# A change to a kernel

A Trainium2 kernel in raw Bass. Each change is traced through the code before it is run; then its result is given, and at the end why.

## The inputs

From the reference program:

~~~python
kernel_name = 'mk_gnn_resnorm_d2_gnn_r8_bd3a6d'
~~~

The reference program's inputs, by name, type and shape:

~~~text
x: float32 [12500, 32]
src: int32 [400000]
dst: int32 [400000]
edge_attr_2: float32 [400000, 2]
edge_attr_3: float32 [400000, 3]
edge_weight: float32 [400000]
L0_gnn_weight: float32 [9, 32, 32]
L0_gnn_root_w: float32 [32, 32]
L0_gnn_root_b: float32 [32]
L1_gnn_w1: float32 [1, 64]
L1_gnn_b1: float32 [64]
L1_gnn_w2: float32 [64, 384]
L1_gnn_b2: float32 [384]
~~~

## The kernel

This version passes the check below. Parts that the changes do not touch are left out, as marked.

~~~python
from contextlib import ExitStack
import concourse.bass as bass
from concourse import mybir
ALU = mybir.AluOpType
ACT = mybir.ActivationFunctionType
F32 = mybir.dt.float32
I32 = mybir.dt.int32
AX_X = mybir.AxisListType.X
P = 128
EP = 125
N = 12500
E = 400000
C = 32
T = E // EP
G = 5
U = 5
B = T // (G * U)
TPP = 25
PL = T // TPP
WINDOW = 64
NP, NJ = 125, 100
TW = 6
HID = 64
R = 384
MUL = 8
ROW = 96
EPS = 1e-5
SLOTS = 3
CREDIT = U
FULL_0, FULL_1 = (1, 3), (2,)
SLOT = [u % SLOTS for u in range(U)]
AGO = [u - max(w for w in range(u - U, u) if SLOT[w % U] == SLOT[u]) for u in range(U)]
def back(g, u, k):
    return (g, u - k) if u >= k else (g - 1, u - k + U)
def place(g, u):
    return (g, u) if u < U else (g + 1, u - U)
def done(g, u):
    return g * U + (u + 1)
def freed(g, u):
    return g * U + (u - AGO[u] + 1 + CREDIT)
def last_round(g, u):
    return g * U + (u - U + 1 + CREDIT)
def filled(g, u, each):
    same = [w for w in range(U) if SLOT[w] == SLOT[u]]
    return g * (len(same) * each) + (same.index(u) + 1) * each
def build_program(nc, x, src, dst, edge_attr_2, edge_attr_3, edge_weight, weight0, root_w, root_b,
                  w1, b1, w2, b2, out):
    spans_dram = nc.dram_tensor("spans_dram", (PL, TW), F32).ap()
    table_dram = nc.dram_tensor("table_dram", (N, ROW), F32).ap()
    with ExitStack() as whole:
        def sbuf(name, shape, dtype=F32, scope=whole):
            return scope.enter_context(nc.sbuf_tensor(name, shape, dtype))
# ... lines 53 to 69 left out
ROWSPLIT = ((0, 112), (112, NP))
EDGES = G * EP
def unit_edges(array, i, u0, n):
    part = array[bass.ds(i * (U * EDGES) + u0 * EDGES, n * EDGES)]
    return part.rearrange("(u p j) -> p u j", u=n, j=G)
def unit_vectors(array, i, n):
    part = array[bass.ds(i * (U * EDGES), U * EDGES)]
    return part.rearrange("(u p j) c -> p u (j c)", u=U, j=G)
def load_passes(eng, keep):
    return eng.value_load(keep["span_i"][0:1, 0:1], min_val=0, max_val=N - 1) // WINDOW + 1
def start_passes(dve, keep, step, steps):
    dve.tensor_scalar(keep["window"][:, :], keep["iota"][:, :], -float(WINDOW), None, ALU.add)
    dve.tensor_scalar(keep["base_now"][:, :], keep["base_f"][0:1, :], -float(WINDOW), None, ALU.add).then_inc(step, 1)
    dve.wait_ge(step, steps + 1)
    return steps + 1
def next_pass(dve, keep, step, before):
    dve.tensor_scalar(keep["window"][:, :], keep["window"][:, :], float(WINDOW), None, ALU.add)
    dve.tensor_scalar(keep["base_now"][:, :], keep["base_now"][:, :], float(WINDOW), None, ALU.add).then_inc(step, 1)
    dve.wait_ge(step, before + 1)
    dve.tensor_scalar(keep["base_i"][:, :].rearrange("o (b u) -> o b u", u=U),
                      keep["base_now"][:, :].rearrange("o (b w) -> o b w", w=TW)[:, :, 0:U], float(N), None, ALU.min).then_inc(step, 1)
    dve.wait_ge(step, before + 2)
def load_offsets(nc, keep, first, n=U):
    row = keep["base_i"][0:1, bass.ds(first, n)]
    _, values = nc.values_load_multi_w_load_instructions(row, engines=(mybir.EngineType.DVE,), min_val=0, max_val=N,
                                                         skip_runtime_bounds_check_because="first destinations are node numbers, and clamped to N")
    return values
def load_indices(sp, src, idx, idx_landed, half, i):
    u0, n = ((0, 3), (3, 2))[half]
    sp.dma_start(idx[half][0:EP, :, :], unit_edges(src, i, u0, n)).then_inc(idx_landed[half], 16)
def gather_unit(pool, table, idx, rows, width, u, gathers_begun, rows_landed, full):
    pool.sem_inc(gathers_begun, 1)
    for j in range(G):
        n = P if j in full else EP
        pool.indirect_dma_start(out=rows[u][0:n, j, 0:width], out_offset=None, in_=table,
                                in_offset=bass.IndirectOffsetOnAxis(ap=idx[u // 3][0:n, u % 3, j:j + 1], axis=0)
                                ).then_inc(rows_landed[u], 16)
PARTS = ((0, 10), (10, 20), (30, 20), (50, 20), (70, 20), (90, 10))
CHUNKS = len(PARTS)
Q = max(q for _, q in PARTS)
def part_of(nodes, n):
    q0, q = PARTS[n]
    return nodes[0:NP, q0 * C:(q0 + q) * C].rearrange("p (q c) -> p q c", c=C)
def variance(dve, square, var, link):
    link(dve.tensor_reduce(var, square, AX_X, ALU.add))
    return dve.tensor_scalar(var, var, 1.0 / C, EPS, ALU.mult, ALU.add)
def scale(dve, part, var, approx, half, link):
    link(dve.reciprocal(approx, approx))
    link(dve.tensor_tensor(half, approx, var, ALU.mult))
    link(dve.scalar_tensor_tensor(out=half, in0=half, scalar=-0.5, in1=approx, op0=ALU.mult, op1=ALU.mult))
    link(dve.scalar_tensor_tensor(out=var, in0=half, scalar=1.5, in1=approx, op0=ALU.add, op1=ALU.mult))
    return dve.tensor_tensor(part, part, var.unsqueeze(2).to_broadcast(list(part.shape)), ALU.mult)
def spline_layer(nc, keep, x, src, dst, edge_attr_2, edge_attr_3, weight0, root_w, root_b, spans_dram, table_dram):
    acc, rel_t, rho_t, nodes, ident, base_f, idx = (keep[k] for k in ("acc", "rel_t", "rho_t", "nodes", "ident", "base_f", "idx"))
    K = 9 * C
    CH = K // 3
    UG = U * G
    STEPS = 11
    DEEP = U
    ADD_LAG = 2
    FOLDS = ((0, 2), (2, 2), (4, 1))
    FOLD_OF = (0, 0, 1, 1, 2)
    FOLD_AT, COLLECT_AT = (None, 1, 2, None, 0), (0, None, 1, 2, None)
    KF = len(FOLDS)
    HALF = 6400
    with ExitStack() as ctx:
        def sbuf(name, shape, dtype=F32):
            return ctx.enter_context(nc.sbuf_tensor(name, shape, dtype))
        def psum(name, shape):
            return ctx.enter_context(nc.psum_tensor(name, shape, F32))
        def ring(name, shape, dtype=F32, n=SLOTS):
            return [sbuf(f"{name}{k}", shape, dtype) for k in range(n)]
        def sem(name):
            return ctx.enter_context(nc.semaphore(name))
# ... lines 144 to 146 left out
        A, H = G * (K + 1), G * WINDOW
# ... lines 148 to 150 left out
        HALVES = [((n % 2) * WINDOW, (n % 2 + 1) * WINDOW) for n in range(DEEP)]
        sums = sbuf("sums", [CH + 1, 3, U * WINDOW])
        wk = sbuf("wk", [CH + 1, 3, C + 1])
        dst_s = sbuf("dst_s", [EP, U, G], I32)
        pos_s = sbuf("pos_s", [EP, U, G * 2])
        vec_s = sbuf("vec_s", [EP, U, G * 3])
        vec_kept = sbuf("vec_kept", [EP, UG, 3])
        factors = sbuf("factors", [EP, UG, 6])
# ... lines 159 to 163 left out
        bias, ones = sbuf("bias", [1, 4, C]), sbuf("ones", [1, NP])
# ... lines 165 to 187 left out
        idx_landed = [sem("l0_idx_a_landed"), sem("l0_idx_b_landed")]
        gathers_begun, window_ready, stream_landed, drained = sem("l0_gathers_begun"), sem("l0_window_ready"), sem("stream_landed"), sem("drained")
        rows_landed = [sem(f"l0_rows_landed{n}") for n in range(U)]
        basis_ready, spread_ready, hot_ready, near_ready = sem("basis_ready"), sem("spread_ready"), sem("l0_hot_ready"), sem("near_ready")
        summed, sums_ready, msg_ready, added = sem("summed"), sem("sums_ready"), sem("l0_msg_ready"), sem("l0_added")
        flat_ready, folded, folds_begun = sem("flat_ready"), sem("folded"), sem("folds_begun")
        agg_turned, agg_used, centred, squared = sem("agg_turned"), sem("agg_used"), sem("centred"), sem("squared")
# ... lines 195 to 198 left out
        GROUPS = [(n, min(4, (NJ - n) // 4)) for n in range(0, NJ, 16)]
        @block.sync
        def _(sp):
# ... lines 202 to 208 left out
            for q in range(4):
                sp.dma_start(rws[q * C:(q + 1) * C, q * C:(q + 1) * C], root_w).then_inc(rw_landed, 16)
            sp.dma_start(bias[:, :, :], root_b.rearrange("(o p c) -> o p c", o=1, p=1).to_broadcast([1, 4, C])).then_inc(bias_landed, 16)
            for lo, hi in ROWSPLIT:
                sp.dma_start(nodes[lo:hi, :], by_node[lo:hi, :]).then_inc(nodes_landed, 16)
            for c in range(3):
                sp.dma_start(wk[0:CH, c, 0:C], weight0[3 * c:3 * c + 3].rearrange("k i o -> (k i) o")).then_inc(wk_landed, 16)
            def load_streams(i):
                sp.dma_start(dst_s[:, :, :], unit_edges(dst, i, 0, U)).then_inc(stream_landed, 16)
                sp.dma_start(pos_s[:, :, :], unit_vectors(edge_attr_2, i, 2)).then_inc(stream_landed, 16)
                sp.dma_start(vec_s[:, :, :], unit_vectors(edge_attr_3, i, 3)).then_inc(stream_landed, 16)
# ... lines 220 to 227 left out
                def body(i, after):
                    g = p * B + i
                    for h, (u0, u1) in enumerate(((0, 3), (3, U))):
                        for u in range(u0, u1):
                            sp.wait_ge(rows_landed[u], g * (16 * G) + 16 * G)
                        load_indices(sp, src, idx, idx_landed, h, after)
                    sp.wait_ge(prep, g * STEPS + 3)
                    load_streams(after)
# ... lines 236 to 273 left out
        def _(dve):
            steps = [0]
            def link(ins):
                steps[0] += 1
                ins.then_inc(step, 1)
                dve.wait_ge(step, steps[0])
# ... lines 280 to 294 left out
            link(dve.tensor_scalar(mid_b[:, :], mid_b[:, :], 1.0 / C, None, ALU.mult))
            dve.tensor_tensor(bias[:, :, :], bias[:, :, :], mid_b[:, :].unsqueeze(2).to_broadcast([1, 4, C]), ALU.subtract).then_inc(rw_ready, 1)
            dve.wait_ge(dst_landed, 16)
            by_unit = dst_i.rearrange("p (u e) -> p u e", e=EDGES)
# ... lines 299 to 308 left out
            link(dve.tensor_scalar(mid_w[:, :], mid_w[:, :], 1.0 / C, None, ALU.mult))
            dve.tensor_tensor(wk[0:CH, :, 0:C], wk[0:CH, :, 0:C], mid_w[:, :].unsqueeze(2).to_broadcast([CH, 3, C]), ALU.subtract).then_inc(wk_ready, 1)
            dve.wait_ge(base_landed, 16)
            first = base_f[:, :].rearrange("e (b w) -> e b w", w=TW)
# ... lines 313 to 317 left out
            def prepare(g, i):
                def chain(ins, k):
                    ins.then_inc(prep, 1)
                    dve.wait_ge(prep, g * STEPS + k)
                tiles = bass.ds(i * UG, UG)
                rel = rel_t[:, tiles].rearrange("e (u j) -> e u j", j=G)
                pos = pos_s[:, :, :].rearrange("e u (j c) -> e (u j) c", c=2)
                vec = vec_s[:, :, :].rearrange("e u (j c) -> e (u j) c", c=3)
                f = factors[:, :, :].rearrange("e t (c k) -> e t c k", k=3)
# ... lines 327 to 331 left out
                dve.tensor_copy(vec_kept[:, :, :], vec)
                dve.tensor_reduce(length[:, :], square[:, :, :], AX_X, ALU.add)
                chain(dve.tensor_scalar(pos, pos, 2.0, -1.0, ALU.mult, ALU.add), 2)
                dve.tensor_scalar(f[:, :, :, 0], pos, -1.0, 0.0, ALU.mult, ALU.max)
                chain(dve.tensor_scalar(f[:, :, :, 2], pos, 0.0, None, ALU.max), 3)
                chain(dve.tensor_tensor(f[:, :, :, 1], f[:, :, :, 0], f[:, :, :, 2], ALU.add), 4)
                chain(dve.tensor_scalar(f[:, :, :, 1], f[:, :, :, 1], -1.0, 1.0, ALU.mult, ALU.add), 5)
            def directions(g, i):
                def chain(ins, k):
                    ins.then_inc(prep, 1)
                    dve.wait_ge(prep, g * STEPS + k)
                vec = vec_kept[:, :, :]
                rho = rho_t[:, bass.ds(i * UG, UG), :]
                dve.wait_ge(near_ready, g + 1)
                chain(dve.reciprocal(near[:, :], near[:, :]), 6)
                chain(dve.tensor_tensor(fix[:, :], near[:, :], near[:, :], ALU.mult), 7)
# ... lines 348 to 352 left out
            def build(g, i, u):
                s = u
                f = factors[:, u * G:(u + 1) * G, :]
                dve.wait_ge(summed, last_round(g, u))
                dve.tensor_tensor(basis[s].rearrange("e t (a b) -> e t a b", b=3),
                                  f[:, :, 0:3].unsqueeze(3).to_broadcast([EP, G, 3, 3]),
                                  f[:, :, 3:6].unsqueeze(2).to_broadcast([EP, G, 3, 3]), ALU.mult).then_inc(basis_ready, 1)
                dve.tensor_tensor(hot[s][:, :, :], window_ps.unsqueeze(1).to_broadcast([EP, G, WINDOW]),
                                  rel_t[:, bass.ds(i * UG + u * G, G)].unsqueeze(2).to_broadcast([EP, G, WINDOW]), ALU.is_equal
                                  ).then_inc(hot_ready, 1)
                dve.wait_ge(basis_ready, done(g, u))
                dve.wait_ge(rows_landed[u], g * (16 * G) + 16 * G)
                dve.tensor_tensor(spread[s][:, :, 0:K].rearrange("e t (k c) -> e t k c", c=C),
                                  basis[s].unsqueeze(3).to_broadcast([EP, G, 9, C]),
                                  rows[u][0:EP, :, :].unsqueeze(2).to_broadcast([EP, G, 9, C]), ALU.mult).then_inc(spread_ready, 1)
            def add(g, u, offset):
                dve.wait_ge(msg_ready, g + 2)
                dve.wait_ge(added, g * U + (u + CREDIT))
                at = acc[0:C + 1, bass.ds(offset, WINDOW)]
                dve.tensor_tensor(at, at, msg_ps[0:C + 1, u * WINDOW:(u + 1) * WINDOW], ALU.add).then_inc(added, 1)
            dve.sem_inc(summed, CREDIT)
            dve.sem_inc(msg_ready, 1)
            dve.sem_inc(added, CREDIT)
            LAG = 2
            with dve.Fori(0, passes) as p:
                next_pass(dve, keep, step, p * 2 + steps[0])
                dve.tensor_copy(window_ps, keep["window"][0:EP, :]).then_inc(window_ready, 1)
                dve.wait_ge(window_ready, p + 1)
                prepare(p * B, 0)
                for u in range(LAG):
                    build(p * B, 0, u)
                def body(i, adds, last):
                    g = p * B + i
                    if adds:
                        offsets = load_offsets(nc, keep, (i - ADD_LAG) * U)
                    for u in range(U):
                        if u + LAG == U:
                            directions(g, i)
                            if not last:
                                prepare(g + 1, i + 1)
                        if u + LAG < U:
                            build(g, i, u + LAG)
                        elif not last:
                            build(g + 1, i + 1, u + LAG - U)
                        if adds:
                            for w in ((), (), (0,), (1, 2), (3, 4))[u]:
                                add(g - ADD_LAG, w, offsets[w])
# ... lines 400 to 410 left out
            def link_n(ins):
                linked[0] += 1
                ins.then_inc(normal_step, 1)
                dve.wait_ge(normal_step, linked[0])
# ... lines 415 to 437 left out
        def _(pe):
# ... lines 439 to 466 left out
            passes = load_passes(pe, keep)
            def sum_edges(g, u):
                s = u
                pe.wait_ge(hot_ready, done(g, u))
                pe.wait_ge(spread_ready, done(g, u))
                pe.wait_ge(flat_ready, last_round(g, u))
                for j in range(G):
                    last = pe.matmul(sums_ps[s][:, 0:K + 1], hot[s][:, j, :], spread[s][:, j, :], start=(j == 0), stop=(j == G - 1))
                last.then_inc(summed, 1)
            def fold(g, k):
                u0, n = FOLDS[k]
                pe.wait_ge(flat_ready, done(g, u0 + n - 1) + CREDIT)
                pe.wait_ge(sums_ready, g * KF + (k + 1))
                pe.sem_inc(folds_begun, 1)
                for w in range(n):
                    for c in range(3):
                        last = pe.transpose(fold_ps[k][0:CH + 1, c, w * WINDOW:(w + 1) * WINDOW], flat[u0 + w][:, c * CH:c * CH + CH + 1],
                                            ident[0:WINDOW, 0:WINDOW])
                last.then_inc(folded, 1)
            def weigh(g):
                pe.wait_ge(sums_ready, g * KF + KF + KF)
                pe.wait_ge(added, g * U + CREDIT)
                for c in range(3):
                    m = CH + (c == 2)
                    last = pe.matmul(msg_ps[0:C + 1, 0:U * WINDOW], wk[0:m, c, :], sums[0:m, c, :], start=(c == 0), stop=(c == 2))
                last.then_inc(msg_ready, 1)
            with pe.Fori(0, passes) as p:
                def body(i, first, last):
                    g = p * B + i
                    for u in range(U):
                        sum_edges(g, u)
                        if u == U - 1 and not first:
                            weigh(g - 1)
                        k = FOLD_AT[u]
                        if k == 0:
                            fold(g, 0)
                        elif k is not None and not first:
                            fold(g - 1, k)
                    if last:
                        for k in range(1, KF):
                            fold(g, k)
                        weigh(g)
# ... lines 509 to 524 left out
        def _(act):
            act.wait_ge(ident_made, 2)
            act.activation(acc[0:C + 1, HALF:], ident[0:C + 1, 64:65].to_broadcast([C + 1, 12800 - HALF]), ACT.Copy).then_inc(acc_zeroed, 1)
            for m in range(len(GROUPS) + 1):
                if m < len(GROUPS):
                    w = GROUPS[m][1] * NP
                    act.wait_ge(x_turned, m + 1)
                    if m >= 2:
                        act.wait_ge(root_ready, m - 1)
                    act.activation(turned_x[m % 2][:, 0:w], x_ps[m % 2][:, 0:w], ACT.Copy).then_inc(x_copied, 1)
                if m >= 1:
                    j0, steps = GROUPS[m - 1]
                    act.wait_ge(root_ready, m)
                    act.activation(nodes[0:NP, j0 * C:j0 * C + steps * P], root_ps[(m - 1) % 2][0:NP, 0:steps * P], ACT.Copy).then_inc(root_used, 1)
            act.sem_inc(flat_ready, CREDIT)
            act.sem_inc(sums_ready, KF)
            act.wait_ge(span_ready, 1)
            passes = load_passes(act, keep)
            def lengths(g):
                act.wait_ge(prep, g * STEPS + 2)
                act.activation(near[:, :], length[:, :], ACT.Sqrt).then_inc(near_ready, 1)
            with act.Fori(0, passes) as p:
                def flatten(g, u):
                    act.wait_ge(summed, done(g, u) + CREDIT)
                    act.wait_ge(folded, g * KF + (FOLD_OF[u] + 1))
                    act.activation(flat[u][:, :], sums_ps[u][:, 0:K + 1], ACT.Copy).then_inc(flat_ready, 1)
                def collect(g, k):
                    u0, n = FOLDS[k]
                    act.wait_ge(folded, g * KF + (k + 1 + KF))
                    act.wait_ge(msg_ready, g + 1)
                    act.activation(sums[:, :, u0 * WINDOW:(u0 + n) * WINDOW], fold_ps[k][0:CH + 1, :, :], ACT.Copy).then_inc(sums_ready, 1)
                def body(i, first, last):
                    g = p * B + i
                    lengths(g)
                    for u in range(U):
                        flatten(g, u)
                        k = COLLECT_AT[u]
                        if k is not None and not first:
                            collect(g - 1, k)
                    if last:
                        for k in range(KF):
                            collect(g, k)
# ... lines 567 to 570 left out
            for n in range(CHUNKS + 2):
# ... lines 572 to 578 left out
                if n >= 2:
# ... lines 580 to 585 left out
                    act.activation(here[:, :, 1:4, 0:MUL], by_place, ACT.Copy)
                    act.activation(here[:, :, 4:6, 0:MUL], by_place[:, :, 0:2, :], ACT.Copy).then_inc(table_ready, 1)
            act.wait_ge(agg_turned, CHUNKS)
            act.activation(acc[0:48, 0:HALF], ident[0:48, 64:65].to_broadcast([48, HALF]), ACT.Copy)
def tensor_edges(nc, keep, src, table_dram, edge_weight, w1, b1, w2, b2):
    acc, rel_t, rho_t, ident, idx = keep["acc"], keep["rel_t"], keep["rho_t"], keep["ident"], keep["idx"]
    c00, c01, c10 = 0.25, 0.25, (3.0 / 32.0) ** 0.5
    k0, k1, k2 = (1.0 / 32.0) ** 0.5, 3.0 ** 0.5 / 8.0, 0.375
    RA = 16 * 16
    OUTS = 16 + 3 * MUL
    I17 = 17
    HALF = 16 * I17
    X, Y = 3, G - 3
    with ExitStack() as ctx:
        def sbuf(name, shape, dtype=F32):
            return ctx.enter_context(nc.sbuf_tensor(name, shape, dtype))
        def ring(name, shape, dtype=F32):
            return [sbuf(f"{name}{n}", shape, dtype) for n in range(SLOTS)]
        def psum(name, shape):
            return ctx.enter_context(nc.psum_tensor(name, shape, F32))
        def sem(name):
            return ctx.enter_context(nc.semaphore(name))
        rows = [sbuf(f"rows1_{n}", [P, G, ROW]) for n in range(U)]
        dist_ab = sbuf("dist_ab", [P, 3 * EDGES])
        DIST = ((0, 3), (3, U))
        dist = [dist_ab[HID * h:HID * (h + 1), (u - DIST[h][0]) * EDGES:(u - DIST[h][0] + 1) * EDGES] for u, h in enumerate((0, 0, 0, 1, 1))]
        hidden = ring("hidden", [P, EDGES])
        hot = ring("hot1", [EP, G, WINDOW])
        rho5 = ring("rho5", [EP, G, 5])
        one = sbuf("one", [EP, 1])
        red = ring("red", [P, 2 * 16])
        along = sbuf("along", [EP, G, MUL])
        prods = ring("prods", [EP, G, OUTS, I17])
        w2p = sbuf("w2p", [P, R])
        w2raw = sbuf("w2raw", [HID + 1, R])
        dots, turn_a, turn_b = [sbuf(name, [EP, G, 3, MUL]) for name in ("dots", "turn_a", "turn_b")]
# ... lines 622 to 624 left out
        TURN = 320
# ... lines 626 to 628 left out
        idx_landed, indices_done = [sem("l1_idx_a_landed"), sem("l1_idx_b_landed")], sem("l1_indices_done")
        dists_done = sem("dists_done")
        dist_landed, acc_clear = [sem("dist_a_landed"), sem("dist_b_landed")], sem("acc_clear")
        hidden_ready, hot_ready, rho_ready = sem("hidden_ready"), sem("l1_hot_ready"), sem("rho_ready")
        window_ready, apart_ready = sem("l1_window_ready"), sem("apart_ready")
        dots_ready, turns_ready, inputs_ready = sem("dots_ready"), sem("turns_ready"), sem("inputs_ready")
        radial_ready = [sem("radial_x_ready"), sem("radial_y_ready")]
        prods_ready = [sem("prods_x_ready"), sem("prods_y_ready")]
        along_ready, full_ready, summed, red_ready = sem("along_ready"), sem("full_ready"), sem("l1_summed"), sem("red_ready")
        turned, added = sem("l1_turned"), sem("l1_added")
        block = ctx.enter_context(nc.Block())
        def load_dist(eng, i, h):
            u0, u1 = DIST[h]
            part = edge_weight[bass.ds(i * (U * EDGES) + u0 * EDGES, (u1 - u0) * EDGES)]
            eng.dma_start(dist_ab[HID * h:HID * (h + 1), 0:(u1 - u0) * EDGES],
                          part.rearrange("(o e) -> o e", o=1).to_broadcast([HID, (u1 - u0) * EDGES])
                          ).then_inc(dist_landed[h], 16)
        @block.sync
        def _(sp):
# ... lines 648 to 657 left out
            with sp.Fori(0, passes) as p:
                def body(i, after):
                    g = p * B + i
                    for h, (u0, u1) in enumerate(DIST):
                        for u in range(u0, u1):
                            sp.wait_ge(rows_landed[u], (g + 1) * (16 * G))
                        load_indices(sp, src, idx, idx_landed, h, after)
# ... lines 665 to 671 left out
        def _(pool):
            pool.sem_inc(prods_ready[1], CREDIT)
            passes = load_passes(pool, keep)
            with pool.Fori(0, passes) as p:
                with pool.Fori(0, B) as i:
                    g = p * B + i
                    for u in range(U):
                        pool.wait_ge(prods_ready[1], g * U + (u - U + 1 + CREDIT))
                        if u in (0, 3):
                            pool.wait_ge(idx_landed[u // 3], (g + 1) * 16)
                        gather_unit(pool, table_dram, idx, rows, ROW, u, gathers_begun, rows_landed, FULL_1)
        @block.scalar
        def _(act):
            act.activation(acc[0:48, 6400:], ident[0:48, 64:65].to_broadcast([48, 6400]), ACT.Copy).then_inc(acc_clear, 1)
            act.wait_ge(w_landed, 96)
            act.sem_inc(hidden_ready, CREDIT)
            passes = load_passes(act, keep)
            with act.Fori(0, passes) as p:
                act.wait_ge(window_ready, p + 2)
                def body(i, after):
                    g = p * B + i
                    for u in range(U):
                        s = SLOT[u]
                        tiles = bass.ds(i * (U * G) + u * G, G)
                        act.wait_ge(full_ready, freed(g, u))
                        act.activation(rho5[s][:, :, 0:3], rho_t[:, tiles, :], ACT.Copy)
                        act.activation(rho5[s][:, :, 3:5], rho_t[:, tiles, 0:2], ACT.Copy).then_inc(rho_ready, 1)
                        h = 0 if u < DIST[0][1] else 1
                        act.wait_ge(dist_landed[h], (g + 1) * 16)
                        act.wait_ge(radial_ready[1], freed(g, u))
                        act.activation(hidden[s][0:HID, :].rearrange("h (j p) -> h j p", p=EP), dist[u].rearrange("h (p j) -> h j p", j=G), ACT.Relu, bias=b1c[HID * h:HID * (h + 1), 0:1],
                                       scale=w1c[HID * h:HID * (h + 1), 0:1]
                                       ).then_inc(hidden_ready, 1)
                        act.wait_ge(summed, freed(g, u))
                        for j in range(G):
                            last = act.activation(hot[s][:, j, :], keep["window"][0:EP, :], ACT.Abs,
                                                  bias=rel_t[:, bass.ds(i * (U * G) + (u * G + j), 1)], scale=-1.0)
                        last.then_inc(apart_ready, 1)
                        act.wait_ge(apart_ready, done(g, u))
                        act.activation(hot[s][:, :, :], hot[s][:, :, :], ACT.Relu, bias=one[:, 0:1], scale=-1.0).then_inc(hot_ready, 1)
                        if u + 1 in (DIST[0][1], DIST[1][1]):
                            act.wait_ge(hidden_ready, done(g, u) + CREDIT)
                            load_dist(act, after, h)
                with act.Fori(0, B - 1) as i:
# ... lines 716 to 721 left out
        def _(pe):
# ... lines 723 to 726 left out
            def radials(g, u):
                s = SLOT[u]
                pe.wait_ge(hidden_ready, done(g, u) + CREDIT)
                for h, (j0, tiles) in enumerate(((0, X), (X, Y))):
                    pe.wait_ge(prods_ready[h], g * U + (u + CREDIT))
                    for j in range(tiles):
                        pe.matmul(radial[h][:, j, 0:R], hidden[s][:, (j0 + j) * EP:(j0 + j + 1) * EP], w2p[:, :], start=True, stop=True)
                    pe.drain().then_inc(radial_ready[h], 1)
            def sum_edges(g, u):
                s = SLOT[u]
                pe.wait_ge(full_ready, done(g, u) + CREDIT)
                pe.wait_ge(hot_ready, done(g, u))
                pe.wait_ge(added, freed(g, u))
                for j in range(G):
                    for k in range(2):
                        last = pe.matmul(sums_ps[s][k * WINDOW:(k + 1) * WINDOW, 0:HALF], hot[s][:, j, :],
                                         prods[s][:, j, MUL + 16 * k:MUL + 16 * (k + 1), :].rearrange("e o i -> e (o i)"),
                                         start=(j == 0), stop=(j == G - 1))
                last.then_inc(summed, 1)
            def turn(g, u):
                s = SLOT[u]
                pe.wait_ge(red_ready, done(g, u))
                for k in range(2):
                    last = pe.matmul(sums_ps[s][k * 32:(k + 1) * 32, TURN:TURN + WINDOW], red[s][:, :], ident[:, k * WINDOW:(k + 1) * WINDOW],
                                     start=True, stop=True)
                last.then_inc(turned, 1)
            with pe.Fori(0, passes) as p:
                radials(p * B, 0)
                def body(i, first, last):
                    g = p * B + i
                    for u in range(U):
                        if u + 1 < U:
                            radials(g, u + 1)
                        elif not last:
                            radials(g + 1, 0)
                        sum_edges(g, u)
                        if u >= 1 or not first:
                            turn(*back(g, u, 1))
                    if last:
                        turn(g, U - 1)
# ... lines 767 to 771 left out
        def _(dve):
# ... lines 773 to 782 left out
            K = HID + 1
# ... lines 784 to 791 left out
            dve.tensor_scalar(pb[:, :, MUL:16], r11[:, :, :, 1], k1, None, ALU.mult)
            dve.tensor_scalar(pb[:, :, 0:MUL], r11[:, :, :, 2], -k2 / 3.0, None, ALU.mult).then_inc(w_zero, 1)
            dve.wait_ge(w_zero, SLOTS + 2)
            dve.scalar_tensor_tensor(out=pb[:, :, 0:MUL], in0=r11[:, :, :, 0], scalar=k0, in1=pb[:, :, 0:MUL], op0=ALU.mult,
# ... lines 796 to 802 left out
            VEC = [EP, G, 3, MUL]
            def inputs_a(g, i, u):
                s = SLOT[u]
                tiles = bass.ds(i * (U * G) + u * G, G)
                comp = rows[u][0:EP, :, :].rearrange("e t (k w) -> e t k w", w=16)
                dve.wait_ge(rho_ready, done(g, u))
                dve.wait_ge(rows_landed[u], (g + 1) * (16 * G))
                dve.tensor_tensor(dots[:, :, :, :], comp[:, :, 1:4, 0:MUL], rho5[s][:, :, 0:3].unsqueeze(3).to_broadcast(VEC), ALU.mult
                                  ).then_inc(dots_ready, 1)
                dve.tensor_tensor(turn_a[:, :, :, :], comp[:, :, 3:6, 0:MUL], rho5[s][:, :, 1:4].unsqueeze(3).to_broadcast(VEC), ALU.mult)
                dve.tensor_tensor(turn_b[:, :, :, :], comp[:, :, 2:5, 0:MUL], rho5[s][:, :, 2:5].unsqueeze(3).to_broadcast(VEC), ALU.mult
                                  ).then_inc(turns_ready, 1)
            def inputs_b(g, u):
                s = SLOT[u]
                comp = rows[u][0:EP, :, :].rearrange("e t (k w) -> e t k w", w=16)
                dve.wait_ge(dots_ready, done(g, u))
                dve.tensor_reduce(comp[:, :, 0, MUL:16], dots[:, :, :, :].rearrange("e t o v -> e t v o"), AX_X, ALU.add)
                dve.wait_ge(turns_ready, done(g, u))
                dve.tensor_tensor(comp[:, :, 1:4, MUL:16], turn_a[:, :, :, :], turn_b[:, :, :, :], ALU.subtract).then_inc(inputs_ready, 1)
            def products(g, u, h, first_of=None):
                s = SLOT[u]
                j0, tiles = ((0, X), (X, Y))[h]
                if h == 0:
                    dve.wait_ge(inputs_ready, done(g, u))
                    dve.wait_ge(summed, freed(g, u))
                dve.wait_ge(radial_ready[h], done(g, u) + CREDIT)
                comp = rows[u][0:EP, j0:j0 + tiles, :].rearrange("e t (k w) -> e t k w", w=16)
                ra = radial[h][:, :, 0:RA].rearrange("e t (o i) -> e t o i", i=16)
                dve.tensor_tensor(prods[s][:, j0:j0 + tiles, 0:16, 0:16], ra, comp[:, :, 0:1, :].to_broadcast([EP, tiles, 16, 16]), ALU.mult)
                offset = None if first_of is None else load_offsets(nc, keep, first_of, 1)[0]
                for j in range(tiles):
                    rb = radial[h][:, j, RA:R].rearrange("e (u i) -> e u i", i=16).unsqueeze(2).to_broadcast([EP, MUL, 3, 16])
                    last = dve.tensor_tensor(prods[s][:, j0 + j, 16:OUTS, 0:16].rearrange("e (u o) i -> e u o i", o=3), rb,
                                             comp[:, j, 1:4, :].unsqueeze(1).to_broadcast([EP, MUL, 3, 16]), ALU.mult)
                last.then_inc(prods_ready[h], 1)
                return offset
            def reduce_along(g, u):
                for h in range(2):
                    dve.wait_ge(prods_ready[h], done(g, u) + CREDIT)
                dve.tensor_reduce(along[:, :, :], prods[SLOT[u]][:, :, 0:MUL, 0:16], AX_X, ALU.add).then_inc(along_ready, 1)
            def spread_along(g, u):
                s = SLOT[u]
                VEC3 = [EP, G, MUL, 3]
                dve.wait_ge(along_ready, done(g, u))
                dve.tensor_tensor(prods[s][:, :, 16:OUTS, 16].rearrange("e t (u o) -> e t u o", o=3),
                                  along[:, :, :].unsqueeze(3).to_broadcast(VEC3),
                                  rho5[s][:, :, 0:3].unsqueeze(2).to_broadcast(VEC3), ALU.mult).then_inc(full_ready, 1)
            def reduce_sums(g, u):
                s = SLOT[u]
                dve.wait_ge(summed, done(g, u) + CREDIT)
                dve.tensor_reduce(red[s][:, 0:16], sums_ps[s][:, 0:HALF].rearrange("w (o i) -> w o i", i=I17), AX_X, ALU.add
                                  ).then_inc(red_ready, 1)
            def add(g, u, offset):
                dve.wait_ge(turned, done(g, u))
                dve.wait_ge(added, g * U + (u + CREDIT))
                at = acc[0:48, bass.ds(offset, WINDOW)]
                dve.tensor_tensor(at, at, sums_ps[SLOT[u]][0:48, TURN:TURN + WINDOW], ALU.add).then_inc(added, 1)
            with dve.Fori(0, passes) as p:
                next_pass(dve, keep, step, p * 2 + steps)
# ... lines 862 to 864 left out
                def body(i, first, last):
                    g = p * B + i
                    for u in range(U):
                        if not last or u + 1 < U:
                            gn, un = place(g, u + 1)
                            i_n = place(i, u + 1)[0]
                            ahead = True
                        else:
                            ahead = False
                        offset = products(g, u, 0, i * U + (u - 2) if u >= 2 or not first else None)
                        if ahead:
                            inputs_a(gn, i_n, un)
                        products(g, u, 1)
                        if ahead:
                            inputs_b(gn, un)
                        reduce_along(g, u)
                        if u >= 1 or not first:
                            reduce_sums(*back(g, u, 1))
                        spread_along(g, u)
                        if u >= 2 or not first:
                            add(*back(g, u, 2), offset)
                    if last:
                        ends = load_offsets(nc, keep, B * U - 2, 2)
                        reduce_sums(g, U - 1)
                        add(g, U - 2, ends[0])
                        add(g, U - 1, ends[1])
# ... lines 891 to 895 left out
def tensor_nodes(nc, keep, out):
    acc, nodes, ident = keep["acc"], keep["nodes"], keep["ident"]
    W = 48
    with ExitStack() as ctx:
        def ring(name, shape):
            return [ctx.enter_context(nc.sbuf_tensor(f"{name}{k}", shape, F32)) for k in range(2)]
        def sem(name):
            return ctx.enter_context(nc.semaphore(name))
        agg_ps = [ctx.enter_context(nc.psum_tensor(f"agg1_ps{n}", [P, 2, 512], F32)) for n in range(2)]
# ... lines 905 to 911 left out
        def _(pe):
            for n, (q0, qn) in enumerate(PARTS):
                if n >= 2:
                    pe.wait_ge(taken, n - 1)
                for q in range(qn):
                    h, at = q // (qn // 2), (q % (qn // 2)) * W
                    j = q0 + q
                    last = pe.transpose(agg_ps[n % 2][0:NP, h, at:at + W], acc[0:W, j:j + NJ * (NP - 1) + 1:NJ], ident[0:W, 0:W])
                last.then_inc(turned, 1)
# ... lines 921 to 923 left out
            def link(ins):
                steps[0] += 1
                ins.then_inc(step, 1)
                dve.wait_ge(step, steps[0])
# ... lines 928 to 954 left out
        def _(act):
            for n in range(CHUNKS + 1):
                if n < CHUNKS:
                    act.wait_ge(centred, n + 1)
                    act.activation(sq[n % 2][:, 0:PARTS[n][1], :], part_of(nodes, n), ACT.Square).then_inc(squared, 1)
                if n >= 1:
                    b, q = (n - 1) % 2, PARTS[n - 1][1]
                    act.wait_ge(var_ready, n)
                    act.activation(rootv[b][:, 0:q], var[b][:, 0:q], ACT.Sqrt).then_inc(root_taken, 1)
        @block.sync
        def _(sp):
            by_node = out.rearrange("(p j) c -> p (j c)", p=NP)
            for n, (q0, q) in enumerate(PARTS):
                cols = slice(q0 * C, (q0 + q) * C)
                sp.wait_ge(result, n + 1)
                for lo, hi in ROWSPLIT:
                    sp.dma_start(by_node[lo:hi, cols], nodes[lo:hi, cols]).then_inc(stored, 16)
            sp.wait_ge(stored, 32 * CHUNKS)
_INS = ["x", "src", "dst", "edge_attr_2", "edge_attr_3", "edge_weight", "L0_gnn_weight", "L0_gnn_root_w", "L0_gnn_root_b",
        "L1_gnn_w1", "L1_gnn_b1", "L1_gnn_w2", "L1_gnn_b2"]
def kernel(**inputs):
# ... lines 976 to 981 left out
    for name in _INS:
        a = _np.ascontiguousarray(inputs[name])
        arrays[f"in_{name}"] = a
        args.append(nc.dram_tensor(f"in_{name}", a.shape, _mybir.dt.from_np(a.dtype), kind="ExternalInput").ap())
    result = nc.dram_tensor("out", (N, C), _mybir.dt.float32, kind="ExternalOutput").ap()
# ... lines 987 to 990 left out
~~~

## The check

Each version is built for the chip and then run in the instruction-level simulator with its race detector on. The run must end, and the outputs must be finite and agree with the reference within bounds. A version can fail by a data race, a semaphore race, a deadlock, NaN or inf, wrong values, a read of memory that it has not written, or a refusal by the build. The simulator fills memory that was never written with NaN and refuses most reads of bytes that still belong to an earlier tile.

## Change 1, to the kernel above

~~~diff
--- before.py
+++ after.py
@@ -152,6 +152,7 @@
         sums = sbuf("sums", [CH + 1, 3, U * WINDOW])
         wk = sbuf("wk", [CH + 1, 3, C + 1])
         dst_s = sbuf("dst_s", [EP, U, G], I32)
+        rel_s = sbuf("rel_s", [EP, U, G])
         pos_s = sbuf("pos_s", [EP, U, G * 2])
         vec_s = sbuf("vec_s", [EP, U, G * 3])
         vec_kept = sbuf("vec_kept", [EP, UG, 3])
@@ -188,7 +189,7 @@
         idx_landed = [sem("l0_idx_a_landed"), sem("l0_idx_b_landed")]
         gathers_begun, window_ready, stream_landed, drained = sem("l0_gathers_begun"), sem("l0_window_ready"), sem("stream_landed"), sem("drained")
         rows_landed = [sem(f"l0_rows_landed{n}") for n in range(U)]
-        basis_ready, spread_ready, hot_ready, near_ready = sem("basis_ready"), sem("spread_ready"), sem("l0_hot_ready"), sem("near_ready")
+        basis_ready, spread_ready, near_ready = sem("basis_ready"), sem("spread_ready"), sem("near_ready")
         summed, sums_ready, msg_ready, added = sem("summed"), sem("sums_ready"), sem("l0_msg_ready"), sem("l0_added")
         flat_ready, folded, folds_begun = sem("flat_ready"), sem("folded"), sem("folds_begun")
         agg_turned, agg_used, centred, squared = sem("agg_turned"), sem("agg_used"), sem("centred"), sem("squared")
@@ -320,7 +321,7 @@
                     ins.then_inc(prep, 1)
                     dve.wait_ge(prep, g * STEPS + k)
                 tiles = bass.ds(i * UG, UG)
-                rel = rel_t[:, tiles].rearrange("e (u j) -> e u j", j=G)
+                rel = rel_s[:, :, :]
                 pos = pos_s[:, :, :].rearrange("e u (j c) -> e (u j) c", c=2)
                 vec = vec_s[:, :, :].rearrange("e u (j c) -> e (u j) c", c=3)
                 f = factors[:, :, :].rearrange("e t (c k) -> e t c k", k=3)
@@ -332,6 +333,7 @@
                 dve.tensor_copy(vec_kept[:, :, :], vec)
                 dve.tensor_reduce(length[:, :], square[:, :, :], AX_X, ALU.add)
                 chain(dve.tensor_scalar(pos, pos, 2.0, -1.0, ALU.mult, ALU.add), 2)
+                dve.tensor_copy(rel_t[:, tiles].rearrange("e (u j) -> e u j", j=G), rel)
                 dve.tensor_scalar(f[:, :, :, 0], pos, -1.0, 0.0, ALU.mult, ALU.max)
                 chain(dve.tensor_scalar(f[:, :, :, 2], pos, 0.0, None, ALU.max), 3)
                 chain(dve.tensor_tensor(f[:, :, :, 1], f[:, :, :, 0], f[:, :, :, 2], ALU.add), 4)
@@ -358,8 +360,7 @@
                                   f[:, :, 0:3].unsqueeze(3).to_broadcast([EP, G, 3, 3]),
                                   f[:, :, 3:6].unsqueeze(2).to_broadcast([EP, G, 3, 3]), ALU.mult).then_inc(basis_ready, 1)
                 dve.tensor_tensor(hot[s][:, :, :], window_ps.unsqueeze(1).to_broadcast([EP, G, WINDOW]),
-                                  rel_t[:, bass.ds(i * UG + u * G, G)].unsqueeze(2).to_broadcast([EP, G, WINDOW]), ALU.is_equal
-                                  ).then_inc(hot_ready, 1)
+                                  rel_s[:, u, :].unsqueeze(2).to_broadcast([EP, G, WINDOW]), ALU.is_equal)
                 dve.wait_ge(basis_ready, done(g, u))
                 dve.wait_ge(rows_landed[u], g * (16 * G) + 16 * G)
                 dve.tensor_tensor(spread[s][:, :, 0:K].rearrange("e t (k c) -> e t k c", c=C),
@@ -467,9 +468,7 @@
             passes = load_passes(pe, keep)
             def sum_edges(g, u):
                 s = u
-                pe.wait_ge(hot_ready, done(g, u))
                 pe.wait_ge(spread_ready, done(g, u))
-                pe.wait_ge(flat_ready, last_round(g, u))
                 for j in range(G):
                     last = pe.matmul(sums_ps[s][:, 0:K + 1], hot[s][:, j, :], spread[s][:, j, :], start=(j == 0), stop=(j == G - 1))
                 last.then_inc(summed, 1)
@@ -546,7 +545,6 @@
             with act.Fori(0, passes) as p:
                 def flatten(g, u):
                     act.wait_ge(summed, done(g, u) + CREDIT)
-                    act.wait_ge(folded, g * KF + (FOLD_OF[u] + 1))
                     act.activation(flat[u][:, :], sums_ps[u][:, 0:K + 1], ACT.Copy).then_inc(flat_ready, 1)
                 def collect(g, k):
                     u0, n = FOLDS[k]
@@ -611,8 +609,9 @@
         dist = [dist_ab[HID * h:HID * (h + 1), (u - DIST[h][0]) * EDGES:(u - DIST[h][0] + 1) * EDGES] for u, h in enumerate((0, 0, 0, 1, 1))]
         hidden = ring("hidden", [P, EDGES])
         hot = ring("hot1", [EP, G, WINDOW])
-        rho5 = ring("rho5", [EP, G, 5])
+        rho5 = [sbuf(f"rho5_{h}", [EP, n * G, 5]) for h, n in enumerate((3, 2))]
         one = sbuf("one", [EP, 1])
+        rel_b = sbuf("rel_b", [EP, U * G])
         red = ring("red", [P, 2 * 16])
         along = sbuf("along", [EP, G, MUL])
         prods = ring("prods", [EP, G, OUTS, I17])
@@ -629,9 +628,9 @@
         idx_landed, indices_done = [sem("l1_idx_a_landed"), sem("l1_idx_b_landed")], sem("l1_indices_done")
         dists_done = sem("dists_done")
         dist_landed, acc_clear = [sem("dist_a_landed"), sem("dist_b_landed")], sem("acc_clear")
-        hidden_ready, hot_ready, rho_ready = sem("hidden_ready"), sem("l1_hot_ready"), sem("rho_ready")
-        window_ready, apart_ready = sem("l1_window_ready"), sem("apart_ready")
-        dots_ready, turns_ready, inputs_ready = sem("dots_ready"), sem("turns_ready"), sem("inputs_ready")
+        hidden_ready, hot_ready, rho_ready = sem("hidden_ready"), sem("l1_hot_ready"), [sem("rho_a_ready"), sem("rho_b_ready")]
+        window_ready, apart_ready, rel_ready = sem("l1_window_ready"), sem("apart_ready"), sem("rel_ready")
+        turns_ready, inputs_ready = sem("turns_ready"), sem("inputs_ready")
         radial_ready = [sem("radial_x_ready"), sem("radial_y_ready")]
         prods_ready = [sem("prods_x_ready"), sem("prods_y_ready")]
         along_ready, full_ready, summed, red_ready = sem("along_ready"), sem("full_ready"), sem("l1_summed"), sem("red_ready")
@@ -686,16 +685,25 @@
             act.wait_ge(w_landed, 96)
             act.sem_inc(hidden_ready, CREDIT)
             passes = load_passes(act, keep)
+            def copy_rho(h, i):
+                u0, n = DIST[h][0], DIST[h][1] - DIST[h][0]
+                tiles = bass.ds(i * (U * G) + u0 * G, n * G)
+                act.activation(rho5[h][:, :, 0:3], rho_t[:, tiles, :], ACT.Copy)
+                act.activation(rho5[h][:, :, 3:5], rho_t[:, tiles, 0:2], ACT.Copy).then_inc(rho_ready[h], 1)
+            copy_rho(0, 0)
             with act.Fori(0, passes) as p:
                 act.wait_ge(window_ready, p + 2)
                 def body(i, after):
                     g = p * B + i
+                    act.activation(rel_b[:, :], rel_t[:, bass.ds(i * (U * G), U * G)], ACT.Copy).then_inc(rel_ready, 1)
                     for u in range(U):
                         s = SLOT[u]
-                        tiles = bass.ds(i * (U * G) + u * G, G)
-                        act.wait_ge(full_ready, freed(g, u))
-                        act.activation(rho5[s][:, :, 0:3], rho_t[:, tiles, :], ACT.Copy)
-                        act.activation(rho5[s][:, :, 3:5], rho_t[:, tiles, 0:2], ACT.Copy).then_inc(rho_ready, 1)
+                        if u == 0:
+                            act.wait_ge(full_ready, g * U + CREDIT)
+                            copy_rho(1, i)
+                        if u == 3:
+                            act.wait_ge(full_ready, done(g, 2) + CREDIT)
+                            copy_rho(0, after)
                         h = 0 if u < DIST[0][1] else 1
                         act.wait_ge(dist_landed[h], (g + 1) * 16)
                         act.wait_ge(radial_ready[1], freed(g, u))
@@ -703,9 +711,11 @@
                                        scale=w1c[HID * h:HID * (h + 1), 0:1]
                                        ).then_inc(hidden_ready, 1)
                         act.wait_ge(summed, freed(g, u))
+                        if u == 0:
+                            act.wait_ge(rel_ready, g + 1)
                         for j in range(G):
                             last = act.activation(hot[s][:, j, :], keep["window"][0:EP, :], ACT.Abs,
-                                                  bias=rel_t[:, bass.ds(i * (U * G) + (u * G + j), 1)], scale=-1.0)
+                                                  bias=rel_b[:, u * G + j:u * G + j + 1], scale=-1.0)
                         last.then_inc(apart_ready, 1)
                         act.wait_ge(apart_ready, done(g, u))
                         act.activation(hot[s][:, :, :], hot[s][:, :, :], ACT.Relu, bias=one[:, 0:1], scale=-1.0).then_inc(hot_ready, 1)
@@ -736,7 +746,6 @@
                 s = SLOT[u]
                 pe.wait_ge(full_ready, done(g, u) + CREDIT)
                 pe.wait_ge(hot_ready, done(g, u))
-                pe.wait_ge(added, freed(g, u))
                 for j in range(G):
                     for k in range(2):
                         last = pe.matmul(sums_ps[s][k * WINDOW:(k + 1) * WINDOW, 0:HALF], hot[s][:, j, :],
@@ -805,26 +814,24 @@
                 s = SLOT[u]
                 tiles = bass.ds(i * (U * G) + u * G, G)
                 comp = rows[u][0:EP, :, :].rearrange("e t (k w) -> e t k w", w=16)
-                dve.wait_ge(rho_ready, done(g, u))
+                if u in (0, 3):
+                    dve.wait_ge(rho_ready[u // 3], g + 1)
                 dve.wait_ge(rows_landed[u], (g + 1) * (16 * G))
-                dve.tensor_tensor(dots[:, :, :, :], comp[:, :, 1:4, 0:MUL], rho5[s][:, :, 0:3].unsqueeze(3).to_broadcast(VEC), ALU.mult
-                                  ).then_inc(dots_ready, 1)
-                dve.tensor_tensor(turn_a[:, :, :, :], comp[:, :, 3:6, 0:MUL], rho5[s][:, :, 1:4].unsqueeze(3).to_broadcast(VEC), ALU.mult)
-                dve.tensor_tensor(turn_b[:, :, :, :], comp[:, :, 2:5, 0:MUL], rho5[s][:, :, 2:5].unsqueeze(3).to_broadcast(VEC), ALU.mult
+                dve.tensor_tensor(dots[:, :, :, :], comp[:, :, 1:4, 0:MUL], rho5[u // 3][:, (u % 3) * G:(u % 3 + 1) * G, 0:3].unsqueeze(3).to_broadcast(VEC), ALU.mult)
+                dve.tensor_tensor(turn_a[:, :, :, :], comp[:, :, 3:6, 0:MUL], rho5[u // 3][:, (u % 3) * G:(u % 3 + 1) * G, 1:4].unsqueeze(3).to_broadcast(VEC), ALU.mult)
+                dve.tensor_tensor(turn_b[:, :, :, :], comp[:, :, 2:5, 0:MUL], rho5[u // 3][:, (u % 3) * G:(u % 3 + 1) * G, 2:5].unsqueeze(3).to_broadcast(VEC), ALU.mult
                                   ).then_inc(turns_ready, 1)
             def inputs_b(g, u):
                 s = SLOT[u]
                 comp = rows[u][0:EP, :, :].rearrange("e t (k w) -> e t k w", w=16)
-                dve.wait_ge(dots_ready, done(g, u))
+                dve.wait_ge(turns_ready, done(g, u))
                 dve.tensor_reduce(comp[:, :, 0, MUL:16], dots[:, :, :, :].rearrange("e t o v -> e t v o"), AX_X, ALU.add)
-                dve.wait_ge(turns_ready, done(g, u))
                 dve.tensor_tensor(comp[:, :, 1:4, MUL:16], turn_a[:, :, :, :], turn_b[:, :, :, :], ALU.subtract).then_inc(inputs_ready, 1)
             def products(g, u, h, first_of=None):
                 s = SLOT[u]
                 j0, tiles = ((0, X), (X, Y))[h]
                 if h == 0:
                     dve.wait_ge(inputs_ready, done(g, u))
-                    dve.wait_ge(summed, freed(g, u))
                 dve.wait_ge(radial_ready[h], done(g, u) + CREDIT)
                 comp = rows[u][0:EP, j0:j0 + tiles, :].rearrange("e t (k w) -> e t k w", w=16)
                 ra = radial[h][:, :, 0:RA].rearrange("e t (o i) -> e t o i", i=16)
@@ -837,8 +844,7 @@
                 last.then_inc(prods_ready[h], 1)
                 return offset
             def reduce_along(g, u):
-                for h in range(2):
-                    dve.wait_ge(prods_ready[h], done(g, u) + CREDIT)
+                dve.wait_ge(prods_ready[1], done(g, u) + CREDIT)
                 dve.tensor_reduce(along[:, :, :], prods[SLOT[u]][:, :, 0:MUL, 0:16], AX_X, ALU.add).then_inc(along_ready, 1)
             def spread_along(g, u):
                 s = SLOT[u]
@@ -846,7 +852,7 @@
                 dve.wait_ge(along_ready, done(g, u))
                 dve.tensor_tensor(prods[s][:, :, 16:OUTS, 16].rearrange("e t (u o) -> e t u o", o=3),
                                   along[:, :, :].unsqueeze(3).to_broadcast(VEC3),
-                                  rho5[s][:, :, 0:3].unsqueeze(2).to_broadcast(VEC3), ALU.mult).then_inc(full_ready, 1)
+                                  rho5[u // 3][:, (u % 3) * G:(u % 3 + 1) * G, 0:3].unsqueeze(2).to_broadcast(VEC3), ALU.mult).then_inc(full_ready, 1)
             def reduce_sums(g, u):
                 s = SLOT[u]
                 dve.wait_ge(summed, done(g, u) + CREDIT)
~~~

### Trace

1. The diff, hunk by hunk.
- `rel_s` [EP, U, G] is added in SBUF, layer 0.
- Layer 0 `hot_ready` is removed.
- `prepare`: the name `rel` now points at `rel_s`.
- `prepare`: a new `tensor_copy` from `rel_s` to `rel_t[:, tiles]`, after chain 2.
- `build`: `hot[s]` reads `rel_s[:, u, :]` and carries no increment.
- Layer 0 `sum_edges`: the waits on `hot_ready` and `flat_ready` go (`hot`, `sums_ps`).
- `flatten`: the wait on `folded` goes (`flat`).
- Layer 1: `rho5` becomes two halves, [EP, 15, 5] and [EP, 10, 5]; `rel_b` [EP, 25] is added.
- Semaphores: `rho_ready` becomes two, `rel_ready` is new, `dots_ready` goes.
- ScalarE: `copy_rho`, the `rel_b` copy, `full_ready` waits at u = 0 and u = 3.
- ScalarE: `rel_ready` wait at u = 0; bias read from `rel_b`.
- Layer 1 `sum_edges`: the wait on `added` goes (`sums_ps`).
- `inputs_a`, `inputs_b`, `products`: new waits and `rho5` indices; the `summed` wait goes (`prods`).
- `reduce_along` waits on `prods_ready[1]` only.
- `spread_along` indexes `rho5` by half.

2. Who writes `rel_s`, and when? The write through `rel` lies in lines 327 to 331 of `prepare`, which are left out. The printed lines define `rel` there and use it nowhere else before the change, and the printed chains start at 2. The copy into `rel_t` follows the chain-2 wait, and chains 3 to 5 complete after it. `rel_s` has no block index: one buffer serves every block i, where `rel_t` had a region per block.

3. Does `rel_s` survive until its last reader? Run `body` with LAG = 2, U = 5.
- Before the loop: `prepare(0, 0)`, then `build(0,0,0)` and `build(0,0,1)`.
- u = 0, 1, 2: `build(g, i, 2)`, `build(g, i, 3)`, `build(g, i, 4)`.
- u = 3: `u + LAG == U`, so `directions`, `prepare(g + 1, i + 1)`, then `build(g + 1, i + 1, 0)`.
- u = 4: `build(g + 1, i + 1, 1)`.
All five builds of block i precede `prepare` of block i + 1, so the values are right, including on the last trip, where no `prepare` runs. The overwrite comes after `directions`, whose chain 6 waits on an instruction issued after `build(g, i, 4)` on the same in-order queue. That wait covers the read.

4. Layer 0 `hot[s]` without `hot_ready`. The `spread` instruction follows `hot` on VectorE and carries `spread_ready`. The Trainium skill's PSUM page gives the VectorE queue as strict FIFO. TensorE waits on `spread_ready >= done(g, u)`, the count of that later instruction, which covers `hot`.

5. Layer 0 `sums_ps[u]` without `pe.wait_ge(flat_ready, last_round(g, u))`. The matmuls of (g, u) overwrite what `flatten(g - 1, u)` reads, so `flat_ready >= 5g + u + 1` is needed. `fold(g, k)` waits for `done(g, u0 + n - 1) + 5`. With `FOLD_AT = (None, 1, 2, None, 0)`:
- After sum(g-1, 4): `fold(g-1, 0)` waits for 5(g-1) + 7 = 5g + 2, which covers u = 0 and 1.
- After sum(g, 1): `fold(g-1, 1)` waits for 5g + 4, which covers u = 2 and 3.
- After sum(g, 2): `fold(g-1, 2)` waits for 5g + 5, which covers u = 4.
On a `first` trip of a later pass, the `last` trip before it ran all folds. Each overwrite has an earlier wait on the same queue.

6. `flat[u]` without the wait on `folded`. `flatten(g, u)` overwrites what `fold(g - 1, FOLD_OF[u])` transposes, and waits for `summed` of sum(g, u). The order on TensorE is fold(g-1, 0), sum(g,0), sum(g,1), fold(g-1, 1), sum(g,2), fold(g-1, 2), sum(g,3), sum(g,4). Each of u = 0, 1 (fold 0), u = 2, 3 (fold 1) and u = 4 (fold 2) has its fold before its sum. The Trainium skill's TensorE page says matmuls start and end in program order and that a transpose is a matmul, so the `summed` increment implies that the fold finished.

7. `rho5` halves. `full_ready` starts at CREDIT, as `done(g, u) + CREDIT` in `sum_edges` shows.
- `copy_rho(1, i)` waits for 5g + 5, which is `spread_along(g-1, 4)`, the last reader of half 1.
- `copy_rho(0, after)` waits for 5g + 8, which is `spread_along(g, 2)`, the last reader of half 0. `inputs_a(g, 2)` ran earlier, during u = 1.
- Counts: `rho_ready[0]` is 1 before the loop and g + 2 after block g, so `inputs_a(g, 0)` waiting for g + 1 is exact. `rho_ready[1]` reaches g + 1 at u = 0 of block g.
- Indices: u = 3, 4 give half 1, columns 0:5 and 5:10, within 10.

8. Does the stricter wait at ScalarE u = 3 close a cycle? ScalarE now needs `spread_along(g, 2)` before `hidden(g, 3)`. `spread_along(g, 2)` needs `products(g, 2)`, so `radials(g, 2)` and `hidden(g, 2)`. It also needs `reduce_sums(g, 1)`, so `sum_edges(g, 1)`. TensorE runs radials(2), sum(1), turn(0), radials(3). Sum(1) needs `hot(g, 1)` and `spread_along(g, 1)`, and neither depends on `hidden(g, 3)`. The `add(g, 0)` after the spread needs turn(0), also before radials(3).
At u = 0, ScalarE needs `spread_along(g-1, 4)`. That trip first runs `inputs_a(g, 0)`, which needs `rho_ready[0] >= g + 1`, raised at ScalarE u = 3 of g - 1. It also runs `reduce_sums(g-1, 3)`, and sum(g-1, 3) comes before `radials(g, 0)`. The chain stays open.

9. `rel_b`. It is written at the top of the body and read as bias after `rel_ready >= g + 1`. The next overwrite follows `act.wait_ge(apart_ready, done(g, 4))`, which covers the last readers. `rel_t` is still filled for every block by the copy of step 2.

10. Layer 1 `sums_ps[s]` without the wait on `added`. SLOT = [0,1,2,0,1], AGO = [2,2,5,3,3]. Number units n = 5g + u. Sum(n) must follow add(n - AGO). It waits for `full_ready` from spread(n), and VectorE issues add(n - 2) after spread(n) in the same trip.
- For AGO = 3 or 5, add(n - 3) precedes spread(n), so the access is covered.
- For u = 0, AGO = 2: sum(g, 0) writes `sums_ps[0][:, 0:272]`, while `add(g-1, 3)` reads `sums_ps[0][0:48, 320:384]`. Take g = 1, n = 5: spread(5) releases both sum(5) and add(3). Before sum(5), TensorE waited in radials(6) for `prods_ready >= 5 + 1 + 5`, which is products(5), earlier than spread(5). `hot_ready` comes from ScalarE, which never waits on `added`. Nothing orders sum(5) after add(3), and u = 1 behaves the same way with slot 1.
The columns are disjoint, but 384 fp32 values are 1536 bytes, inside one 2 KiB bank, and partitions 0 to 47 are shared. The Trainium skill's PSUM page states that a TensorE write and a VectorE read in one bank and quadrant collide even on disjoint columns. The allocation line is left out; the printed indices put both accesses in one tensor within its first 512 columns. The removed `pe.wait_ge(added, freed(g, u))` was the only guard: freed(1, 0) = 9, which is add(3) plus the credit.

11. `prods[s]` without the wait on `summed`. Products(n) must follow sum(n - AGO). `reduce_sums(n - 2)` in trip n - 1 waits for sum(n - 2), which is enough for AGO ≥ 2. The `dots` and `prods_ready[0]` waits are replaced by waits on later VectorE instructions.

12. Weighing. Layer 0 closes, and no cycle appears. The fault that remains is step 10: a TensorE write and a VectorE read of one PSUM bank and quadrant, unordered on every schedule, first at block 1, u = 0 of layer 1. The forecast is a PSUM bank conflict reported as a data race. Some doubt remains over whether the detector tracks banks rather than bytes.

Verdict before the run: it fails with a data race (chance of passing: 27 in 100).

### Result

The version failed with a data race.

~~~text
PsumBankConflict: PSUM bank conflict (core 0): PE WRITE(sums1_ps0) and the earlier DVE READ(sums1_ps0) both use PSUM bank 5, partitions 0-31, and nothing orders them: the earlier instruction is DVE instruction #5215 and engine PE is only synchronized with DVE instructions through #5214.
Prior Instruction I-3477 : DVE TensorTensor out=[dt.float32@acc_set:R[DVE_tmp_3480][[12800, 48], [1, 64]]] in=[dt.float32@acc_set:R[DVE_tmp_3480][[12800, 48], [1, 64]], dt.float32@sums1_ps0_set+320:[[512, 48], [1, 64]]] op=AluOpType.add  update:S[l1_added]++1
Current Instruction I-2866 :  PE Matmult wait:S[l1_hot_ready]>=R[PE_tmp_2863] out=[dt.float32@sums1_ps0_set:[[512, 64], [1, 272]]] in=[dt.float32@prods0_set+136:[[3400, 125], [1, 272]], dt.float32@hot10_set:[[320, 125], [1, 64]]] start_tensor_calc=True stop_tensor_calc=False tile_size=(128, 64) tile_position=(0, 0) 
~~~

## Trying a fix

Step 10 found it: the PE write to `sums1_ps0` is the u = 0 matmul, the DVE read at +320 is `add(g-1, 3)`, #5215, and PE is synchronized only through #5214. A repair must supply `added >= freed(g, u)` before the layer 1 matmuls, ordering u = 1 on slot 1 too.

~~~diff
--- before.py
+++ after.py
@@ -747,4 +747,5 @@
                 pe.wait_ge(full_ready, done(g, u) + CREDIT)
                 pe.wait_ge(hot_ready, done(g, u))
+                pe.wait_ge(added, freed(g, u))
                 for j in range(G):
                     for k in range(2):
~~~

For u = 0, `freed(g, 0)` is 5g + 4, the credit plus `add(g-1, 3)`; u = 1 gets `add(g-1, 4)` likewise. The new risk is a cycle through the waits on `full_ready` in ScalarE. `add(n-2)` needs turn(n-2) and sum(n-1), both earlier on TensorE than sum(n), and neither needs `hidden(n+1)`, so none closes. A second fault hidden behind the first, in layer 1 or a left-out line, remains the main doubt. Chance of passing: 90 in 100.

The patched version passed the check.

The run confirms that the wait ends the bank conflict and that no other fault shows; the patched version was not run on a chip. The patch cures the fault. It takes back one removed line and gives up the overlap of a u = 0 or u = 1 matmul with the `add` two units back. For u = 2, 3 and 4 the wait on `full_ready` already gave the order. The other removals passed together, none tested alone.

## Why change 1 failed

The deciding rule comes from the message and from the PSUM page cited in step 10: two engines in one bank and quadrant at once collide, even on disjoint columns. Before the change `pe.wait_ge(added, freed(g, u))` kept the matmul behind the read. A chip is harmed whenever the two overlap, with a collision error and mostly wrong read data (not run).

The trace in hindsight. The forecast was right, and step 10, which holds, decided it with the right accesses, columns and count of 9. The message settles both doubts: the detector tracks banks, and the row pitch of 512 fp32 bears out the one bank that step 10 inferred with the allocation left out. The other removed waits remain absent in the patched version, consistent with steps 4 to 6 and 11. Steps 2 and 3 rested on the left-out write through `rel`. Step 10 and the try count a starting credit on layer 1's `added`, whose increment is not printed; it is inferred from the wait in `add`. Step 7 inferred the `full_ready` credit, and steps 7 and 9 took `after` and the trip order from left-out loop lines.

To carry over. When a wait is removed from a matmul that writes a reused PSUM slot, list every other engine's access to that bank and quadrant, including disjoint columns. Test the shortest reuse distance of an uneven ring against where the reader falls relative to the increment that the matmul still waits on.
